# A change to a kernel

A Trainium2 kernel in raw Bass for eight cores. Each change is traced through the code before it is run; then its result is given, and at the end why.

## The inputs

From the reference program:

~~~python
kernel_name = 'mk_recurrent_d1_jaxref_1024_4e6351'
~~~

The reference program's inputs, by name, type and shape, before any split over the cores:

~~~text
L0_attn_x: float32 [2, 8192, 1024]
L0_attn_Wq: float32 [1024, 1024]
L0_attn_bq: float32 [1024]
L0_attn_Wk: float32 [1024, 1024]
L0_attn_bk: float32 [1024]
L0_attn_Wv: float32 [1024, 1024]
L0_attn_bv: float32 [1024]
L0_attn_Wo: float32 [1024, 1024]
L0_attn_bo: float32 [1024]
L0_ffn_W_fc: float32 [4096, 1024]
L0_ffn_ln_w: float32 [4096]
L0_ffn_ln_b: float32 [4096]
L0_ffn_W_proj: float32 [1024, 4096]
~~~

## The kernel

This version passes the check below. Parts that the changes do not touch are left out, as marked.

~~~python
import numpy as np
from contextlib import ExitStack
import ml_dtypes
import concourse.bass as bass
import concourse.mybir as mybir
F32 = mybir.dt.float32
BF16 = mybir.dt.bfloat16
AF = mybir.ActivationFunctionType
ALU = mybir.AluOpType
AXX = mybir.AxisListType.X
D = 1024
HP = 8
FF = 4096
HCN = FF // 128
SEQ = 8192
NG = SEQ // 512
OWN = SEQ // 4
LN_EPS = 1e-5
ABS_EPS = 1e-6
def build():
    nc = bass.Bass("TRN2", target_bir_lowering=False)
    def inp(name, shape, dt=F32):
        return nc.dram_tensor(name, shape, dt, kind="ExternalInput").ap()
    x_kv = inp("x_kv", [SEQ, D])
# ... lines 25 to 27 left out
    Wo = inp("Wo", [D, D])
    bq_c = inp("bq_c", [128, 8])
    bk_c = inp("bk_c", [128, 8])
    bv_c = inp("bv_c", [128, 8])
    bo_r = inp("bo_r", [128, D])
    WfT = inp("WfT", [HCN, 128, D])
    WpT = inp("WpT", [HCN, 128, D])
    lnw_i = inp("lnw", [128, HCN])
    lnb_i = inp("lnb", [128, HCN])
    tabk = inp("tabk", [NG, 128, 4096], BF16)
    tabq = inp("tabq", [4, 128, 4096], BF16)
    ind_i = inp("ind", [128, 128], BF16)
    mask_i = inp("mask", [128, 512], BF16)
    y = nc.dram_tensor("y", [OWN, D], F32, kind="ExternalOutput").ap()
# ... lines 42 to 48 stand in the diff
        return es.enter_context(nc.sbuf_tensor(name, shape, dt))
    S = nc.alloc_semaphore
    identb = sb("identb", [128, 128], BF16)
    ones_f = sb("ones_f", [128, 128])
    epscol = sb("epscol", [128, 1])
    ind16 = sb("ind16", [128, 128], BF16)
    masks = sb("masks", [128, 512], BF16)
    bqc = sb("bqc", [128, 8])
    bkc = sb("bkc", [128, 8])
    bvc = sb("bvc", [128, 8])
    lnwc = sb("lnwc", [128, HCN])
    lnbc = sb("lnbc", [128, HCN])
    uacc = sb("uacc", [16, 4])
    udiag = sb("udiag", [16, 16])
# ... lines 63 to 66 left out
    Q_sb = sb("Q_sb", [128, HP * OWN], BF16)
    psS = [es.enter_context(nc.psum_tensor(f"psS{i}", [128, 1024], F32)) for i in range(2)]
    pb = [es.enter_context(nc.psum_tensor(f"pb{i}", [128, 512], F32)) for i in range(4)]
    esA = ExitStack()
    sbA = lambda name, shape, dt=F32: esA.enter_context(nc.sbuf_tensor(name, shape, dt))
# ... lines 72 to 81 left out
    pbb = sbA("pbb", [128, 1024], BF16)
    kr = [sbA(f"kr{i}", [128, 1024], BF16) for i in range(2)]
    sq = [sbA(f"sq{i}", [128, 1024], BF16) for i in range(2)]
    Vst = [sbA(f"Vst{i}", [128, 8 * 4 * 192], BF16) for i in range(2)]
    gt = [sbA(f"gt{i}", [128, D]) for i in range(2)]
    gjunk = sbA("gjunk", [128, D], BF16)
    bst = sbA("bst", [128, 4 * 2 * 6])
    mv = [sbA(f"mv{i}", [128, 8]) for i in range(2)]
    lnv = sbA("lnv", [128, 4])
    rst = [sbA(f"rst{i}", [128, 4]) for i in range(2)]
    esA.close()
    esW = ExitStack()
    wfc = esW.enter_context(nc.sbuf_tensor("wfc", [128, HCN * D], BF16))
    acc1 = esW.enter_context(nc.sbuf_tensor("acc1", [128, D], F32))
# ... lines 96 to 138 stand in the diff
    q_wv = S("q_wv")
    q_wq = S("q_wq")
    q_x = [S(f"q_x{i}") for i in range(4)]
    s_bst = S("bn_stats_done")
    s_mv = S("mean_var_done")
    s_lnv = S("ln_of_var")
    s_rst = S("rstd_done")
    s_xn = S("x_normed")
    s_tr = S("x_transposed")
    s_xev = S("xnT_copied")
    s_xo = S("own_xnT_kept")
    q_xn = S("q_xn")
    q_tab = [S("q_tab0"), S("q_tab1")]
    s_k = S("qk_projected")
# ... lines 153 to 164 left out
    s_gabs = S("gabs_summed")
    s_gd = S("gamma_dve")
    s_gp = S("gamma_pe")
    s_bd = S("bound_dve")
    s_bp = S("bound_pe")
    s_ba = S("bound_act")
    q_kv = [S(f"q_kv{i}") for i in range(4)]
    s_S = S("scores")
    s_ex = S("exps")
    s_mask = S("masked")
    s_pv = S("pv")
    s_ue = S("unit_copied")
    s_nr = S("unit_norm_steps")
    q_wf = [S("q_wf0"), S("q_wf1")]
# ... lines 179 to 198 stand in the diff
    s_si = S("silu_done")
    s_wo = S("wo_done")
    s_o = S("out_steps")
    q_y = [S("q_y0"), S("q_y1")]
    KU = lambda g, p: 4 * g + 4 * (g // 4) + p
    QU = lambda s, p: 20 * s + 16 + p
    NU = 80
    NST = [16 * s + 16 for s in range(4)]
    UNITS = [(q, s) for q in range(8) for s in range(4)]
    G0 = [0]
    for q, s in UNITS:
        G0.append(G0[-1] + NST[s])
    NSTEP = G0[-1]
    STEPS = [(u, q, s, kc, max(0, kc // 4 - 4 * s)) for u, (q, s) in enumerate(UNITS) for kc in range(NST[s])]
    DIAG = [kc >= 16 * s for (u, q, s, kc, a) in STEPS]
# ... lines 214 to 229 stand in the diff
        e.wait_ge(s_vev, 8 * NG)
        e.wait_ge(s_xo, NG)
        e.wait_ge(s_gabs, 64)
        e.wait_ge(s_uk, 2 * NG)
        e.wait_ge(s_bd, 4)
        e.wait_ge(s_gd, 3)
        e.wait_ge(q_ko[0], 16 * 32)
        e.wait_ge(q_ko[1], 16 * 32)
        e.wait_ge(q_vo[0], 16 * 8)
        e.wait_ge(q_vo[1], 16 * 8)
        e.wait_ge(q_xn, 16 * 4)
# ... lines 241 to 256 stand in the diff
                e.wait_ge(s_xn, 4 * (g - 1) + sub + 1)
            r0 = 512 * g + 128 * sub
            e.dma_start(out=xt[:, sub * D:(sub + 1) * D], in_=x_kv[r0:r0 + 128, :]).then_inc(q_x[sub], 16)
        def load_tab(t):
            s, r = divmod(t, 5)
            if t >= 2:
                e.wait_ge(s_rope, 4 * (t - 1))
            src = tabq[s] if r == 4 else tabk[4 * s + r]
            e.dma_start(out=tab[t % 2][:], in_=src).then_inc(q_tab[t % 2], 16)
        def store_k(g, p):
            n = 4 * g + p
            e.wait_ge(s_rope, KU(g, p) + 1)
            e.dma_start(out=K_dram.rearrange("(r f) p c -> f p r c", f=4)[p][:, :, g * 512:(g + 1) * 512],
                        in_=kr[n % 2][:].rearrange("p (r c) -> p r c", r=2)).then_inc(q_ko[n % 2], 16)
# ... lines 271 to 283 left out
        for g in range(NG):
# ... lines 285 to 287 left out
                load_x(g + 2, 0)
                load_x(g + 2, 1)
            store_k(g, 1)
            if g + 2 < NG:
                load_x(g + 2, 2)
                load_x(g + 2, 3)
            store_k(g, 2)
            store_k(g, 3)
            if t + 2 < 20:
                load_tab(t + 2)
            e.wait_ge(s_vev, 8 * (g + 1))
            e.dma_start(out=V_dram.rearrange("q p (c v) -> p q c v", v=192)[:, :, 4 * g:4 * g + 4, :],
                        in_=Vst[g % 2][:].rearrange("p (q c v) -> p q c v", q=8, c=4)).then_inc(q_vo[g % 2], 16)
# ... lines 301 to 344 stand in the diff
        e.memset(identb[:], 0.0).then_inc(s_const, 1)
        e.wait_ge(s_const, 1)
        e.affine_select(out=identb[:], in_=identb[:], compare_op=ALU.not_equal, fill=1.0, base=0,
                        pattern=[[-1, 128]], channel_multiplier=1)
        e.memset(epscol[:], LN_EPS)
        e.memset(uacc[:], 0.0).then_inc(s_const, 1)
        wv = lambda w: w.rearrange("(c p) n -> p c n", p=128)
        wsv = lambda w: w[:].rearrange("p (c n) -> p c n", c=8)
        for p in range(4):
            e.dma_start(out=wsv(Wk_sb)[:, :, 256 * p:256 * (p + 1)],
                        in_=wv(Wk_p)[:, :, 256 * p:256 * (p + 1)]).then_inc(q_wk[p], 16)
            if p == 0:
                e.dma_start(out=wsv(Wv_sb), in_=wv(Wv)).then_inc(q_wv, 16)
        e.dma_start(out=wsv(Wq_sb), in_=wv(Wq_p)).then_inc(q_wq, 16)
        e.memset(ones_f[:], 1.0)
# ... lines 360 to 367 left out
        for g in range(NG):
            s, k = divmod(g, 4)
# ... lines 370 to 375 left out
            if k == 3:
                e.wait_ge(s_xo, 4 * (s + 1))
                e.dma_start(out=xn_dram[s], in_=xo[s % 2][:]).then_inc(q_xn, 16)
            for j in range(4 * g, 4 * g + 4):
                load_g(j)
        proj_over(e)
        def load_w(j):
            src = WfT[j] if j < 32 else WpT[j - 32]
            e.dma_start(out=wfb[j % 2][:], in_=src).then_inc(q_wf[j % 2], 16)
        e.memset(acc1[:], 0.0)
        e.memset(acc0[:], 0.0).then_inc(s_const, 1)
        load_w(0)
        load_w(1)
        for j in range(64):
            e.wait_ge(s_tern, j + 1)
            if j >= 32:
                e.dma_start(out=wp_dram[j - 32], in_=wpo[j % 2][:]).then_inc(q_wp[j % 2], 16)
# ... lines 393 to 400 stand in the diff
            w = 4 * g + sub
            e.wait_ge(s_xn, w + 1)
            if w >= 2:
                e.wait_ge(s_xev, w - 1)
            for fc in range(8):
                tr = e.transpose(tr_ps[w % 2][:, fc * 128:(fc + 1) * 128], xnb[w % 2][:, fc * 128:(fc + 1) * 128],
                                 identb[:])
            tr.then_inc(s_tr, 1)
        def project_k(g, p):
            u = KU(g, p)
            if p == 0:
                e.wait_ge(s_xev, 4 * (g + 1))
            if g == 0:
# ... lines 414 to 416 left out
            for ab, bank in ((0, kA), (1, kB)):
                for fc in range(8):
                    c = fc * D + 256 * p + 128 * ab
                    mm = e.matmul(bank, Wk_sb[:, c:c + 128], xnT[g % 2][:, fc * 512:(fc + 1) * 512],
                                  start=(fc == 0), stop=(fc == 7))
            mm.then_inc(s_k, 1)
        def project_q(s, p):
# ... lines 424 to 433 left out
            for ab in range(2):
                for fc in range(8):
                    c = fc * D + 256 * p + 128 * ab
                    mm = e.matmul(banks[ab], Wq_sb[:, c:c + 128], xo[s % 2][:, fc * 512:(fc + 1) * 512],
                                  start=(fc == 0), stop=(fc == 7))
            mm.then_inc(s_k, 1)
        def project_v(g, sub):
# ... lines 441 to 447 left out
            for fc in range(8):
                for half, bank in ((0, v0), (1, v1)):
                    mm = e.matmul(bank[:], xnT[g % 2][:, fc * 512 + sub * 128:fc * 512 + (sub + 1) * 128],
                                  Wv_sb[:, fc * D + 512 * half:fc * D + 512 * (half + 1)],
                                  start=(fc == 0), stop=(fc == 7))
            mm.then_inc(s_v, 1)
# ... lines 454 to 461 left out
        for g in range(NG):
            more = g + 1 < NG
# ... lines 464 to 468 left out
            if more:
# ... lines 470 to 474 left out
            if more:
# ... lines 476 to 478 left out
            if more:
                transpose_x(g + 1, 2)
            project_v(g, 2)
            if more:
# ... lines 483 to 500 left out
        e.matmul(pb[2][:, 0:16], ones_f[0:16, :], udiag[:], start=True, stop=True).then_inc(s_bp, 1)
        e.wait_ge(s_gd, 1)
        e.matmul(pb[3][:, 0:2], ones_f[:], gs2[:], start=True, stop=True).then_inc(s_gp, 1)
        proj_over(e)
        def scores(G):
            u, q, s, kc, a = STEPS[G]
            if G >= 2:
                e.wait_ge(s_ex, G - 1)
            if kc % 16 == 0 and kc // 16 == s:
                e.wait_ge(q_kv[s], 32 * (q + 1))
            b = psS[G % 2]
            qc = q * OWN + s * 512
            e.matmul(b[:, 128 * a:512], Ksb[0:64, 128 * kc:128 * (kc + 1)], Q_sb[0:64, qc + 128 * a:qc + 512],
                     start=True, stop=True)
            e.matmul(b[:, 512 + 128 * a:1024], Ksb[64:128, 128 * kc:128 * (kc + 1)],
                     Q_sb[64:128, qc + 128 * a:qc + 512], start=True, stop=True,
                     tile_position=(64, 0)).then_inc(s_S, 1)
        def weigh(G):
            u, q, s, kc, a = STEPS[G]
            if DIAG[G]:
                e.wait_ge(s_mask, NDIAG[G + 1])
            else:
                e.wait_ge(s_ex, G + 1)
            first, last = kc == 0, kc == NST[s] - 1
            if first and u:
                e.wait_ge(s_ue, u)
            P = Pb[G % 3]
# ... lines 528 to 586 stand in the diff
            e.wait_ge(s_mv, 4 * (g + 1))
            if g:
                e.wait_ge(s_rst, g)
            if g >= 2:
                e.wait_ge(s_xn, 4 * (g - 1))
            e.activation(out=lnv[:], in_=mv[g % 2][:].rearrange("p (s k) -> p s k", k=2)[:, :, 1], func=AF.Ln,
                         bias=epscol[:]).then_inc(s_lnv, 1)
            e.wait_ge(s_lnv, g + 1)
            e.activation(out=rst[g % 2][:], in_=lnv[:], func=AF.Exp, scale=-0.5).then_inc(s_rst, 1)
        def copy_x(g, sub):
            w = 4 * g + sub
            e.wait_ge(s_tr, w + 1)
            if sub == 0 and g >= 2:
# ... lines 600 to 602 left out
        def copy_qk(u, p, banks, bias):
# ... lines 604 to 606 left out
            for ab in range(2):
                e.activation(out=kab[u % 2][:, 512 * ab:512 * (ab + 1)], in_=banks[ab], func=AF.Identity,
                             bias=bias[:, 2 * p + ab:2 * p + ab + 1]).then_inc(s_kev, 1)
        def copy_v(g, sub):
# ... lines 611 to 614 left out
            for half, bank in ((0, v0), (1, v1)):
                dst = Vst[g % 2][:].rearrange("p (q c k d) -> p q c k d", q=8, c=4, k=3)
                e.copy(out=dst[:, 4 * half:4 * half + 4, sub, 0:3:2, :],
# ... lines 618 to 628 left out
        for g in range(NG):
            more = g + 1 < NG
            copy_qk(KU(g, 0), 0, (kA, kB), bkc)
            if more:
# ... lines 633 to 636 left out
            if more:
                copy_x(g + 1, 0)
            copy_v(g, 1)
            if more:
# ... lines 641 to 643 left out
            if more:
                copy_x(g + 1, 2)
            copy_v(g, 2)
            if more:
# ... lines 648 to 652 left out
            if g % 4 == 3:
                for p in range(4):
                    copy_qk(QU(g // 4, p), p, (kA, kB) if p % 2 == 0 else (v0[:], v1[:]), bqc)
        e.wait_ge(s_bd, 3)
        e.activation(out=bias8[:], in_=bias8[:], func=AF.Ln).then_inc(s_ba, 1)
        e.wait_ge(s_ba, 1)
        e.activation(out=bias8[:], in_=bias8[:], func=AF.Exp, scale=0.5).then_inc(s_ba, 1)
        proj_over(e)
        for G in range(NSTEP):
            u, q, s, kc, a = STEPS[G]
            e.wait_ge(s_S, G + 1)
            if G >= 3:
                e.wait_ge(s_pv, G - 2)
# ... lines 666 to 688 stand in the diff
            for sub in range(4):
                w = 4 * g + sub
                e.wait_ge(q_x[sub], 16 * (g + 1))
                if w >= 4:
                    e.wait_ge(s_mv, w - 3)
                for hf in range(2):
                    e.bn_stats(out=bst[:, 12 * sub + 6 * hf:12 * sub + 6 * hf + 6],
                               in_=xt[:, sub * D + 512 * hf:sub * D + 512 * (hf + 1)]).then_inc(s_bst, 1)
            for sub in range(4):
                w = 4 * g + sub
                e.wait_ge(s_bst, 2 * w + 2)
                if sub == 0 and g >= 2:
                    e.wait_ge(s_rst, g - 1)
                e.bn_aggr(out=mv[g % 2][:, 2 * sub:2 * sub + 2],
                          in_=bst[:, 12 * sub:12 * sub + 12]).then_inc(s_mv, 1)
        def normalise(g, sub):
# ... lines 705 to 708 left out
            e.tensor_scalar(out=xnb[w % 2][:], in0=xt[:, sub * D:(sub + 1) * D], scalar1=mv[g % 2][:, 2 * sub:2 * sub + 1],
                            scalar2=rst[g % 2][:, sub:sub + 1], op0=ALU.subtract, op1=ALU.mult).then_inc(s_xn, 1)
# ... lines 711 to 735 left out
        def rotate_q(s, p):
            rotate(QU(s, p), p, 5 * s + 4,
                   Q_sb[:].rearrange("p (k f t) -> p f k t", k=2, f=4)[:, p, :, s * 512:(s + 1) * 512])
        def max_k(g):
            e.wait_ge(s_ind, KU(g, 3) + 1)
            e.reduce_max(uacc[:, 2:3], ku[0:16, :], axis=AXX).then_inc(s_uk, 1)
            e.wait_ge(s_uk, 2 * g + 1)
            e.tensor_max(uacc[:, 0:1], uacc[:, 0:1], uacc[:, 2:3]).then_inc(s_uk, 1)
        def max_q(s):
            e.wait_ge(s_ind, QU(s, 3) + 1)
            e.reduce_max(uacc[:, 3:4], qu[0:16, :], axis=AXX).then_inc(s_uq, 1)
            e.wait_ge(s_uq, 2 * s + 1)
            e.tensor_max(uacc[:, 1:2], uacc[:, 1:2], uacc[:, 3:4]).then_inc(s_uq, 1)
        stats(0)
        for sub in range(4):
            normalise(0, sub)
        for g in range(NG):
            more = g + 1 < NG
            if more:
                stats(g + 1)
# ... lines 756 to 758 left out
            if more:
# ... lines 760 to 762 left out
            if more:
# ... lines 764 to 780 left out
        e.reduce_sum(gs2[:], gsum[:].rearrange("p (w j) -> p w j", w=2), axis=AXX).then_inc(s_gd, 1)
        e.wait_ge(s_bp, 1)
        e.reduce_max(bias8[:], pb[2][:, 0:16].rearrange("p (q h) -> p q h", h=2), axis=AXX).then_inc(s_bd, 1)
        e.wait_ge(s_gp, 1)
        e.tensor_scalar(out=thr[:, 0:2], in0=pb[3][:, 0:2], scalar1=0.5 / (D * FF), scalar2=0.5 * ABS_EPS,
                        op0=ALU.mult, op1=ALU.add).then_inc(s_gd, 1)
# ... lines 787 to 791 left out
        def ternary(j):
            w, i = j // 32, j % 2
            hc = j % 32
            e.wait_ge(q_wf[i], 16 * (j // 2 + 1))
            if j:
                e.wait_ge(s_tern, j)
            e.tensor_scalar(out=ta[:], in0=wfb[i][:], scalar1=thr[:, w:w + 1], scalar2=None, op0=ALU.is_gt)
            e.tensor_scalar(out=tb[:], in0=wfb[i][:], scalar1=thr[:, 2 + w:3 + w], scalar2=None,
                            op0=ALU.is_lt).then_inc(s_tn, 1)
            e.wait_ge(s_tn, j + 1 if w == 0 else 32 + 3 * hc + 1)
            if w == 0:
                e.tensor_sub(wfc[:, hc * D:(hc + 1) * D], ta[:], tb[:]).then_inc(s_tern, 1)
            else:
                e.tensor_sub(ta[:], ta[:], tb[:]).then_inc(s_tn, 1)
                if hc == 0:
                    e.wait_ge(s_const, 4)
                if hc >= 2:
                    e.wait_ge(q_wp[i], 16 * (hc // 2))
                e.wait_ge(s_tn, 32 + 3 * hc + 2)
                e.tensor_scalar_mul(wpo[i][:], ta[:], lnwc[:, hc:hc + 1]).then_inc(s_tn, 1)
                e.scalar_tensor_tensor(out=acc0[:], in0=ta[:], scalar=lnbc[:, hc:hc + 1], in1=acc0[:],
                                       op0=ALU.mult, op1=ALU.add)
                e.wait_ge(s_tn, 32 + 3 * hc + 3)
                e.tensor_add(acc1[:], acc1[:], wpo[i][:]).then_inc(s_tern, 1)
        def unit_copy(u):
            e.wait_ge(s_pv, G0[u + 1])
            if u:
                e.wait_ge(s_nr, 12 * u)
            e.tensor_copy(out=rs[0:64, :], in_=cA[64:128, :])
            e.tensor_copy(out=rs[64:128, :], in_=cB[0:64, :])
            e.tensor_copy(out=cx[0:64, :], in_=cA[0:64, :])
            e.tensor_copy(out=cx[64:128, :], in_=cB[64:128, :]).then_inc(s_ue, 1)
        def unit_norm(u, k):
            q, s = UNITS[u]
            c = slice(128 * k, 128 * (k + 1))
            qc = q * OWN + s * 512 + 128 * k
            n = 12 * u + 3 * k
            e.wait_ge(s_ue, u + 1)
            e.reciprocal(out=rs[:, c], in_=rs[:, c]).then_inc(s_nr, 1)
            e.wait_ge(s_nr, n + 1)
# ... lines 832 to 841 stand in the diff
                i = kc % 4
                m = masks[:, 128 * i:128 * (i + 1)].rearrange("p (h t) -> p h t", h=1).broadcast_to([128, 2, 128])
                e.tensor_mul(P, P, m).then_inc(s_mask, 1)
            if u and kc in (3, 5, 7, 9):
                unit_norm(u - 1, (kc - 3) // 2)
            if G in PREP:
                ternary(PREP[G])
# ... lines 849 to 912 stand in the diff
        block.scalar(scalar_program)
        block.vector(vector_program)
        block.gpsimd(gpsimd_program)
    es.close()
    return nc
BF = ml_dtypes.bfloat16
def kv_rows(m):
    rows = []
    for g in range(NG):
        for t in [m] + [i for i in range(4) if i != m]:
            rows.append(np.arange((4 * g + t) * 128, (4 * g + t + 1) * 128))
    return np.concatenate(rows)
def own_rows(m):
    return np.concatenate([np.arange((4 * g + m) * 128, (4 * g + m + 1) * 128) for g in range(NG)])
def eo_perm():
    i = np.arange(D // 2).reshape(4, 1, 128)
    return np.concatenate([2 * i, 2 * i + 1], axis=1).reshape(D)
def rope_tables(pos):
    i = np.arange(D // 2, dtype=np.float32)
    fc = np.power(np.float32(10000.0), -2.0 * i / np.float32(D)).astype(np.float32)
    n = len(pos) // 512
    ang = pos.astype(np.float32)[None, :] * fc[:, None]
    cs = np.stack([np.cos(ang), np.sin(ang)], axis=0).reshape(2, 4, 128, n, 512)
    return np.ascontiguousarray(cs.transpose(3, 2, 1, 0, 4)).reshape(n, 128, 4096).astype(BF)
def prep_core(inp, c):
    b, m = divmod(c, 4)
# ... lines 939 to 951 left out
    return {
        "x_kv": np.ascontiguousarray(x[b][rows]),
# ... lines 954 to 960 left out
        "bo_r": np.ascontiguousarray(np.broadcast_to(f("L0_attn_bo"), (128, D))),
        "WfT": np.ascontiguousarray(Wf.reshape(HCN, 128, 8, 128).transpose(0, 3, 2, 1)).reshape(HCN, 128, D),
        "WpT": np.ascontiguousarray(Wp.T).reshape(HCN, 128, D),
        "lnw": np.ascontiguousarray(f("L0_ffn_ln_w").reshape(HCN, 128).T),
        "lnb": np.ascontiguousarray(f("L0_ffn_ln_b").reshape(HCN, 128).T),
# ... lines 966 to 975 left out
def kernel(**inputs):
# ... lines 977 to 981 left out
    for c in range(8):
        b, m = divmod(c, 4)
        out[b][own_rows(m)] = res.results[c]["y"]
    return out
~~~

## The check

Each version is built for the chip and then run in the instruction-level simulator with its race detector on. The run must end, and the outputs must be finite and agree with the reference within bounds. A version can fail by a data race, a semaphore race, a deadlock, NaN or inf, wrong values, a read of memory that it has not written, or a refusal by the build. The simulator fills memory that was never written with NaN and refuses most reads of bytes that still belong to an earlier tile.

## Change 1, to the kernel above

~~~diff
--- before.py
+++ after.py
@@ -42,7 +42,7 @@
     K_dram = nc.dram_tensor("K_dram", [HP, 128, SEQ], BF16).ap()
     V_dram = nc.dram_tensor("V_dram", [HP, 128, 64 * 192], BF16).ap()
     xn_dram = nc.dram_tensor("xn_dram", [4, 128, 4096], BF16).ap()
-    h_dram = nc.dram_tensor("h_dram", [HCN, 128, OWN], BF16).ap()
+    z_dram = nc.dram_tensor("z_dram", [HCN, 128, OWN], F32).ap()
     wp_dram = nc.dram_tensor("wp_dram", [HCN, 128, D], BF16).ap()
     es = ExitStack()
     def sb(name, shape, dt=F32):
@@ -96,43 +96,41 @@
     acc0 = esW.enter_context(nc.sbuf_tensor("acc0", [128, D], F32))
     esB = ExitStack()
     sbB = lambda name, shape, dt=F32: esB.enter_context(nc.sbuf_tensor(name, shape, dt))
+    xn5 = [sbB(f"xn5{i}", [128, 4096], BF16) for i in range(2)]
+    zst = [sbB(f"zst{i}", [128, 512]) for i in range(4)]
+    wfb = [sbB(f"wfb{i}", [128, D]) for i in range(2)]
+    ta = sbB("ta", [128, D], BF16)
+    tb = sbB("tb", [128, D], BF16)
+    wpo = [sbB(f"wpo{i}", [128, D], BF16) for i in range(2)]
     Ksb = sbB("Ksb", [128, SEQ], BF16)
     Vsb = sbB("Vsb", [128, 64 * 192], BF16)
     Pb = [sbB(f"Pb{i}", [128, 1024], BF16) for i in range(3)]
     rs = sbB("rs", [128, 512])
     cx = sbB("cx", [128, 512])
-    wfb = [sbB(f"wfb{i}", [128, D]) for i in range(2)]
-    ta = sbB("ta", [128, D], BF16)
-    tb = sbB("tb", [128, D], BF16)
-    wpo = [sbB(f"wpo{i}", [128, D], BF16) for i in range(2)]
     esB.close()
-    esC = ExitStack()
-    sbC = lambda name, shape, dt=F32: esC.enter_context(nc.sbuf_tensor(name, shape, dt))
-    wpp = sbC("wpp", [128, HCN * D], BF16)
-    meanc = sbC("meanc", [128, 16])
-    negmu = sbC("negmu", [128, 16])
-    varc = sbC("varc", [128, 16])
-    rstdc = sbC("rstdc", [128, 16])
-    esC1 = ExitStack()
-    sbC1 = lambda name, shape, dt=F32: esC1.enter_context(nc.sbuf_tensor(name, shape, dt))
-    xn5 = [sbC1(f"xn5{i}", [128, 4096], BF16) for i in range(2)]
-    hbuf = [sbC1(f"hbuf{i}", [128, 512], BF16) for i in range(4)]
-    hsq = sbC1("hsq", [128, 512], BF16)
-    has = [sbC1(f"has{i}", [128, 512]) for i in range(2)]
-    haq = [sbC1(f"haq{i}", [128, 512]) for i in range(2)]
-    esC1.close()
-    esC.close()
-    esW.close()
     esD = ExitStack()
     sbD = lambda name, shape, dt=F32: esD.enter_context(nc.sbuf_tensor(name, shape, dt))
+    zb = [sbD(f"zb{i}", [128, D]) for i in range(3)]
     wo_sb = sbD("wo_sb", [128, 8 * D], BF16)
-    hcol = [sbD(f"hcol{i}", [128, HCN * 128], BF16) for i in range(2)]
     bob = sbD("bob", [128, D])
+    t1 = [sbD(f"t1{i}", [128, 512]) for i in range(2)]
+    hT = [sbD(f"hT{i}", [128, HCN * 256], BF16) for i in range(2)]
+    hsq = [sbD(f"hsq{i}", [128, D], BF16) for i in range(2)]
+    hs = sbD("hs", [128, D])
+    hq = sbD("hq", [128, D])
+    hs1 = sbD("hs1", [128, 256])
+    hq1 = sbD("hq1", [128, 256])
     xf = [sbD(f"xf{i}", [128, D]) for i in range(2)]
     out = [sbD(f"out{i}", [128, D]) for i in range(2)]
-    t1 = [sbD(f"t1{i}", [128, 512]) for i in range(2)]
-    gg = [sbD(f"gg{i}", [128, 512]) for i in range(2)]
+    meanc = sbD("meanc", [128, 16])
+    negmu = sbD("negmu", [128, 16])
+    varc = sbD("varc", [128, 16])
+    rstdc = sbD("rstdc", [128, 16])
     esD.close()
+    esW.close()
+    esW2 = ExitStack()
+    wpp = esW2.enter_context(nc.sbuf_tensor("wpp", [128, HCN * D], BF16))
+    esW2.close()
     s_const = S("const_by_gpsimd")
     q_const = S("q_const")
     q_wk = [S(f"q_wk{i}") for i in range(4)]
@@ -179,20 +177,24 @@
     s_tn = S("ternary_steps")
     s_tern = S("ternary_done")
     q_wp = [S("q_wp0"), S("q_wp1")]
+    q_xt = [S("q_xt0"), S("q_xt1")]
+    s_f = S("fc_done")
+    s_zc = S("fc_copied")
+    q_z = [S(f"q_z{i}") for i in range(4)]
     q_w2 = S("q_w2")
     q_wo = S("q_wo")
-    q_xt = [S("q_xt0"), S("q_xt1")]
-    s_f = S("fc_done")
+    q_bo = S("q_bo")
+    q_zb = [S(f"q_zb{i}") for i in range(3)]
     s_gelu = S("gelu_done")
-    s_hs = S("h_stat_steps")
+    s_hsq = S("h_squared")
+    s_ha = S("h_added")
+    s_hqa = S("h2_added")
+    s_hr = S("h_sums_folded")
     s_cp = S("c_rows_pe")
     s_cc = S("c_rows_copied")
     s_st = S("h_stats_pe")
     s_sd = S("h_stats_dve")
     s_sa = S("h_stats_act")
-    q_h = [S(f"q_h{i}") for i in range(4)]
-    q_bo = S("q_bo")
-    q_c = [S("q_c0"), S("q_c1")]
     q_f = [S("q_f0"), S("q_f1")]
     s_pj = S("proj_done")
     s_t = S("t_steps")
@@ -214,16 +216,22 @@
     NDIAG = [0]
     for d in DIAG:
         NDIAG.append(NDIAG[-1] + d)
-    PREP = {}
-    for q in range(8):
-        for k, (s, kc) in enumerate(((1, 2), (1, 10), (2, 2), (2, 12), (2, 22), (3, 2), (3, 16), (3, 30))):
-            PREP[G0[4 * q + s] + kc] = 8 * q + k
+    PREP = {4 + 8 * j: j for j in range(32)}
+    PREP.update({324 + 18 * j: 32 + j for j in range(32)})
+    FILL0, FILL1 = 64, 1168
+    SLOTS = [(4 - a) + 1 if FILL0 <= G < FILL1 else 0 for G, (u, q, s, kc, a) in enumerate(STEPS)]
+    FILL = [8 * 4 * HCN * sum(SLOTS[:G]) // sum(SLOTS) for G in range(NSTEP + 1)]
+    FDONE = [next(G for G in range(NSTEP) if FILL[G + 1] >= 8 * n + 8) for n in range(4 * HCN)]
+    BLOCKS_AT = {G: [n for n in range(4 * HCN) if FDONE[n] == G] for G in set(FDONE)}
+    FREE_AT = {G0[4 * q + 3] + 16 * r + 15: (q + 1, r) for q in range(7) for r in range(4)}
     tr_ps = [psS[0][:, 0:512].bitcast(BF16), psS[0][:, 512:1024].bitcast(BF16)]
     kA, kB = psS[1][:, 0:512], psS[1][:, 512:1024]
     v0, v1 = pb[0], pb[1]
     ku, qu = pb[2], pb[3]
     cA, cB = pb[0], pb[1]
-    fps = [pb[2][:, 0:512], pb[3][:, 0:512], psS[0][:, 0:512], psS[0][:, 512:1024]]
+    fps = [pb[2], pb[3]]
+    cps = [psS[0][:, 0:512], psS[0][:, 512:1024]]
+    stp = pb[0]
     wop = [psS[1][:, 0:512], psS[1][:, 512:1024]]
     def proj_over(e):
         e.wait_ge(s_ind, NU)
@@ -241,16 +249,15 @@
     def attn_over(e):
         e.wait_ge(s_pv, NSTEP)
         e.wait_ge(s_nr, 12 * 32)
+    def ffn1_over(e):
+        e.wait_ge(s_f, 4 * HCN)
+        e.wait_ge(s_zc, 4 * HCN)
+        for i in range(4):
+            e.wait_ge(q_z[i], 16 * HCN)
+    def prep_over(e):
         e.wait_ge(s_tern, 64)
         e.wait_ge(q_wp[0], 16 * 16)
         e.wait_ge(q_wp[1], 16 * 16)
-    def ffn1_over(e):
-        e.wait_ge(s_f, 4 * HCN)
-        e.wait_ge(s_hs, 3 * 4 * HCN)
-        e.wait_ge(s_sd, 4)
-        e.wait_ge(s_sa, 2)
-        for i in range(4):
-            e.wait_ge(q_h[i], 16 * HCN)
     def sync_program(e):
         def load_x(g, sub):
             if g:
@@ -301,44 +308,43 @@
             if g % 4 == 3 and t + 3 < 20:
                 load_tab(t + 3)
         proj_over(e)
-        for q in range(8):
-            for r in range(4):
-                if q:
-                    e.wait_ge(s_pv, G0[4 * (q - 1) + 3] + 16 * r + 16)
-                e.dma_start(out=Ksb[:, 2048 * r:2048 * (r + 1)],
-                            in_=K_dram[q, :, 2048 * r:2048 * (r + 1)]).then_inc(q_kv[r], 16)
-                e.dma_start(out=Vsb[:, 16 * 192 * r:16 * 192 * (r + 1)],
-                            in_=V_dram[q, :, 16 * 192 * r:16 * 192 * (r + 1)]).then_inc(q_kv[r], 16)
+        e.dma_start(out=xn5[0][:], in_=xn_dram[0]).then_inc(q_xt[0], 16)
+        e.dma_start(out=xn5[1][:], in_=xn_dram[1]).then_inc(q_xt[1], 16)
+        def load_kv(q, r):
+            e.dma_start(out=Ksb[:, 2048 * r:2048 * (r + 1)],
+                        in_=K_dram[q, :, 2048 * r:2048 * (r + 1)]).then_inc(q_kv[r], 16)
+            e.dma_start(out=Vsb[:, 16 * 192 * r:16 * 192 * (r + 1)],
+                        in_=V_dram[q, :, 16 * 192 * r:16 * 192 * (r + 1)]).then_inc(q_kv[r], 16)
+        for r in range(4):
+            load_kv(0, r)
+        for G in range(NSTEP):
+            for n in BLOCKS_AT.get(G, []):
+                tt, hc = divmod(n, HCN)
+                e.wait_ge(s_zc, n + 1)
+                e.dma_start(out=z_dram[hc, :, tt * 512:(tt + 1) * 512], in_=zst[n % 4][:]).then_inc(q_z[n % 4], 16)
+                if hc == HCN - 1 and tt + 2 < 4:
+                    e.wait_ge(s_f, n + 1)
+                    e.dma_start(out=xn5[tt % 2][:], in_=xn_dram[tt + 2]).then_inc(q_xt[tt % 2], 16)
+            if G in FREE_AT:
+                e.wait_ge(s_pv, G + 1)
+                load_kv(*FREE_AT[G])
+        ffn1_over(e)
+        prep_over(e)
+        for i in range(8):
+            e.dma_start(out=wpp[:].rearrange("p (c n) -> p c n", c=HCN)[:, 4 * i:4 * i + 4, :],
+                        in_=wp_dram.rearrange("c p n -> p c n")[:, 4 * i:4 * i + 4, :]).then_inc(q_w2, 16)
+        def load_xf(tc):
+            if tc >= 2:
+                e.wait_ge(s_o, 8 * (tc - 1))
+            e.dma_start(out=xf[tc % 2][:], in_=x_kv[tc * 512:tc * 512 + 128, :]).then_inc(q_f[tc % 2], 16)
         attn_over(e)
-        for tt in range(4):
-            if tt < 2:
-                e.dma_start(out=xn5[tt][:], in_=xn_dram[tt]).then_inc(q_xt[tt], 16)
-        e.dma_start(out=wpp[:].rearrange("p (c n) -> p c n", c=HCN),
-                    in_=wp_dram.rearrange("c p n -> p c n")).then_inc(q_w2, 16)
-        for n in range(4 * HCN):
-            tt, hc = divmod(n, HCN)
-            e.wait_ge(s_gelu, n + 1)
-            e.dma_start(out=h_dram[hc, :, tt * 512:(tt + 1) * 512], in_=hbuf[n % 4][:]).then_inc(q_h[n % 4], 16)
-            if hc == HCN - 1 and tt + 2 < 4:
-                e.wait_ge(s_f, n + 1)
-                e.dma_start(out=xn5[tt % 2][:], in_=xn_dram[tt + 2]).then_inc(q_xt[tt % 2], 16)
-        ffn1_over(e)
-        def load_tok(tc):
-            if tc >= 2:
-                e.wait_ge(s_pj, 2 * (tc - 1))
-            e.dma_start(out=hcol[tc % 2][:].rearrange("p (c t) -> p c t", c=HCN),
-                        in_=h_dram[:, :, tc * 128:(tc + 1) * 128].rearrange("c p t -> p c t")).then_inc(q_c[tc % 2], 16)
-            if tc >= 2:
-                e.wait_ge(s_o, 6 * (tc - 1))
-            e.dma_start(out=xf[tc % 2][:], in_=x_kv[tc * 512:tc * 512 + 128, :]).then_inc(q_f[tc % 2], 16)
-        load_tok(0)
-        e.dma_start(out=bob[:], in_=bo_r).then_inc(q_bo, 16)
-        load_tok(1)
+        load_xf(0)
+        load_xf(1)
         for tc in range(16):
-            e.wait_ge(s_o, 6 * (tc + 1))
+            e.wait_ge(s_o, 8 * (tc + 1))
             e.dma_start(out=y[tc * 128:(tc + 1) * 128, :], in_=out[tc % 2][:]).then_inc(q_y[tc % 2], 16)
             if tc + 2 < 16:
-                load_tok(tc + 2)
+                load_xf(tc + 2)
         e.wait_ge(q_y[0], 16 * 8)
         e.wait_ge(q_y[1], 16 * 8)
     def gpsimd_program(e):
@@ -393,8 +399,32 @@
             if j + 2 < 64:
                 load_w(j + 2)
         ffn1_over(e)
+        prep_over(e)
         e.dma_start(out=wo_sb[:].rearrange("p (c n) -> p c n", c=8),
                     in_=Wo.rearrange("(c p) n -> p c n", p=128)).then_inc(q_wo, 16)
+        e.dma_start(out=bob[:], in_=bo_r).then_inc(q_bo, 16)
+        def load_z(k):
+            b, i = divmod(k, 8)
+            if k >= 3:
+                e.wait_ge(s_gelu, k - 2)
+            e.dma_start(out=zb[k % 3][:].rearrange("p (c t) -> p c t", c=4),
+                        in_=z_dram.rearrange("c p t -> p c t")[:, 4 * i:4 * i + 4, 256 * b:256 * (b + 1)]
+                        ).then_inc(q_zb[k % 3], 16)
+        for k in range(3):
+            load_z(k)
+        e.wait_ge(s_pv, NSTEP)
+        for k in range(64):
+            b = k // 8
+            if k + 3 < 64:
+                load_z(k + 3)
+            e.wait_ge(s_hsq, k + 1)
+            if k % 8 == 0:
+                if b:
+                    e.wait_ge(s_hr, 2 * b)
+                e.tensor_copy(out=hq[:], in_=hsq[k % 2][:]).then_inc(s_hqa, 1)
+            else:
+                e.wait_ge(s_hqa, k)
+                e.tensor_add(hq[:], hq[:], hsq[k % 2][:]).then_inc(s_hqa, 1)
     def tensor_program(e):
         e.wait_ge(s_const, 2)
         def transpose_x(g, sub):
@@ -528,59 +558,86 @@
             e.matmul(cA[:, 128 * a:512], Vsb[:, 192 * kc:192 * kc + 128], P[:, 128 * a:512], start=first, stop=last)
             e.matmul(cB[:, 128 * a:512], Vsb[:, 192 * kc + 64:192 * kc + 192], P[:, 512 + 128 * a:1024],
                      start=first, stop=last).then_inc(s_pv, 1)
+        def ffn_in(k):
+            n, fc = divmod(k, 8)
+            tt, hc = divmod(n, HCN)
+            if fc == 0:
+                if hc == 0:
+                    e.wait_ge(q_xt[tt % 2], 16 * (tt // 2 + 1))
+                if tt == 0:
+                    e.wait_ge(s_tern, hc + 1)
+                if n >= 2:
+                    e.wait_ge(s_zc, n - 1)
+            mm = e.matmul(fps[n % 2][:], wfc[:, hc * D + fc * 128:hc * D + (fc + 1) * 128],
+                          xn5[tt % 2][:, fc * 512:(fc + 1) * 512], start=(fc == 0), stop=(fc == 7))
+            if fc == 7:
+                mm.then_inc(s_f, 1)
         for G in range(NSTEP + 2):
             if G < NSTEP:
                 scores(G)
+                for k in range(FILL[G], FILL[G + 1]):
+                    ffn_in(k)
             if G >= 2:
                 weigh(G - 2)
-        attn_over(e)
+        e.wait_ge(s_ex, NSTEP)
+        prep_over(e)
         for i, a in enumerate((acc1, acc1, acc0, acc0)):
-            e.matmul(fps[i], ones_f[:], a[:, 512 * (i % 2):512 * (i % 2) + 512], start=True, stop=True).then_inc(s_cp, 1)
-        def stats(tt):
-            e.wait_ge(s_hs, 3 * HCN * (tt + 1))
-            for k in range(4):
-                e.matmul(pb[0][:, 4 * tt + k:4 * tt + k + 1], has[tt % 2][:, 128 * k:128 * (k + 1)], ones_f[:, 0:1],
+            if i >= 2:
+                e.wait_ge(s_cc, i - 1)
+            e.matmul(cps[i % 2], ones_f[:], a[:, 512 * (i % 2):512 * (i % 2) + 512],
+                     start=True, stop=True).then_inc(s_cp, 1)
+        def out_proj(k):
+            tc, half = divmod(k, 2)
+            if k == 0:
+                e.wait_ge(q_wo, 16)
+            if k % 8 == 0:
+                e.wait_ge(s_nr, 12 * (28 + tc // 4 + 1))
+            if k >= 2:
+                e.wait_ge(s_o, 4 * (k - 2) + 2)
+            for cc in range(8):
+                mm = e.matmul(wop[half], Q_sb[:, cc * OWN + tc * 128:cc * OWN + (tc + 1) * 128],
+                              wo_sb[:, cc * D + half * 512:cc * D + (half + 1) * 512],
+                              start=(cc == 0), stop=(cc == 7))
+            mm.then_inc(s_wo, 1)
+        def ffn_out(k):
+            tc, half = divmod(k, 2)
+            b = tc // 2
+            if k == 0:
+                e.wait_ge(q_w2, 16 * 8)
+                e.wait_ge(s_zc, 4 * HCN)
+            if k >= 2:
+                e.wait_ge(s_t, 2 * k - 3)
+            for hc in range(HCN):
+                if k % 4 == 0 and hc % 4 == 0:
+                    e.wait_ge(s_gelu, 8 * b + hc // 4 + 1)
+                c = hc * 256 + (tc % 2) * 128
+                mm = e.matmul(fps[half][:], hT[b % 2][:, c:c + 128],
+                              wpp[:, hc * D + half * 512:hc * D + (half + 1) * 512],
+                              start=(hc == 0), stop=(hc == HCN - 1))
+            mm.then_inc(s_pj, 1)
+        def stats(b):
+            e.wait_ge(s_hr, 2 * (b + 1))
+            if b == 0:
+                e.wait_ge(s_ue, 32)
+            else:
+                e.wait_ge(s_sd, 4 * b)
+            for t in range(2):
+                e.matmul(stp[:, 2 * b + t:2 * b + t + 1], hs1[:, 128 * t:128 * (t + 1)], ones_f[:, 0:1],
                          start=True, stop=True)
-                mm = e.matmul(pb[1][:, 4 * tt + k:4 * tt + k + 1], haq[tt % 2][:, 128 * k:128 * (k + 1)],
-                              ones_f[:, 0:1], start=True, stop=True)
+                mm = e.matmul(stp[:, 16 + 2 * b + t:17 + 2 * b + t], hq1[:, 128 * t:128 * (t + 1)], ones_f[:, 0:1],
+                              start=True, stop=True)
             mm.then_inc(s_st, 1)
-        for n in range(4 * HCN):
-            tt, hc = divmod(n, HCN)
-            if hc == 0:
-                e.wait_ge(q_xt[tt % 2], 16 * (tt // 2 + 1))
-            if n < 4:
-                e.wait_ge(s_cc, n + 1)
-            else:
-                e.wait_ge(s_gelu, n - 3)
-            for fc in range(8):
-                mm = e.matmul(fps[n % 4], wfc[:, hc * D + fc * 128:hc * D + (fc + 1) * 128],
-                              xn5[tt % 2][:, fc * 512:(fc + 1) * 512], start=(fc == 0), stop=(fc == 7))
-            mm.then_inc(s_f, 1)
-            if tt and hc == 3:
-                stats(tt - 1)
-        stats(3)
-        ffn1_over(e)
-        e.wait_ge(q_w2, 16)
+        out_proj(0)
+        out_proj(1)
         for tc in range(16):
-            e.wait_ge(q_c[tc % 2], 16 * (tc // 2 + 1))
-            for half in range(2):
-                k = 2 * tc + half
-                if k >= 2:
-                    e.wait_ge(s_t, 2 * k - 3)
-                for hc in range(HCN):
-                    mm = e.matmul(fps[half], hcol[tc % 2][:, hc * 128:(hc + 1) * 128],
-                                  wpp[:, hc * D + half * 512:hc * D + (half + 1) * 512],
-                                  start=(hc == 0), stop=(hc == HCN - 1))
-                mm.then_inc(s_pj, 1)
-                if k == 0:
-                    e.wait_ge(q_wo, 16)
-                if k >= 2:
-                    e.wait_ge(s_o, 3 * (k - 2) + 1)
-                for cc in range(8):
-                    mm = e.matmul(wop[half], Q_sb[:, cc * OWN + tc * 128:cc * OWN + (tc + 1) * 128],
-                                  wo_sb[:, cc * D + half * 512:cc * D + (half + 1) * 512],
-                                  start=(cc == 0), stop=(cc == 7))
-                mm.then_inc(s_wo, 1)
+            ffn_out(2 * tc)
+            if tc % 2 == 0:
+                stats(tc // 2)
+            if tc:
+                out_proj(2 * tc)
+            ffn_out(2 * tc + 1)
+            if tc:
+                out_proj(2 * tc + 1)
     def scalar_program(e):
         e.wait_ge(s_const, 2)
         def rstd(g):
@@ -666,23 +723,56 @@
             e.activation(out=Pb[G % 3][:].rearrange("p (h t) -> p h t", h=2)[:, :, 128 * a:512],
                          in_=psS[G % 2][:].rearrange("p (h t) -> p h t", h=2)[:, :, 128 * a:512],
                          func=AF.Exp, scale=0.125, bias=bias8[:, q:q + 1]).then_inc(s_ex, 1)
-        attn_over(e)
-        for n in range(4 * HCN):
-            e.wait_ge(s_f, n + 1)
-            if n >= 4:
-                e.wait_ge(q_h[n % 4], 16 * (n // 4))
-                e.wait_ge(s_hs, 3 * (n - 3))
-            e.activation(out=hbuf[n % 4][:], in_=fps[n % 4], func=AF.Gelu).then_inc(s_gelu, 1)
-        e.wait_ge(s_sd, 4)
-        e.activation(out=varc[:], in_=varc[:], func=AF.Ln, bias=epscol[:]).then_inc(s_sa, 1)
-        e.wait_ge(s_sa, 1)
-        e.activation(out=rstdc[:], in_=varc[:], func=AF.Exp, scale=-0.5).then_inc(s_sa, 1)
-        ffn1_over(e)
-        for k in range(32):
+        def gelu(k):
+            b, i = divmod(k, 8)
+            h = hT[b % 2][:, 1024 * i:1024 * (i + 1)]
+            e.wait_ge(q_zb[k % 3], 16 * (k // 3 + 1))
+            if i == 0 and b >= 2:
+                e.wait_ge(s_pj, 4 * (b - 1))
+                e.wait_ge(s_ha, 8 * (b - 1))
+            e.activation(out=h, in_=zb[k % 3][:], func=AF.Gelu).then_inc(s_gelu, 1)
+            if k == 0:
+                e.wait_ge(s_pv, NSTEP)
+            if k >= 2:
+                e.wait_ge(s_hqa, k - 1)
+            e.wait_ge(s_gelu, k + 1)
+            e.activation(out=hsq[k % 2][:], in_=h, func=AF.Square).then_inc(s_hsq, 1)
+        def rstd_h(b):
+            e.wait_ge(s_sd, 4 * (b + 1))
+            e.activation(out=varc[:, 2 * b:2 * b + 2], in_=varc[:, 2 * b:2 * b + 2], func=AF.Ln,
+                         bias=epscol[:]).then_inc(s_sa, 1)
+            e.wait_ge(s_sa, 2 * b + 1)
+            e.activation(out=rstdc[:, 2 * b:2 * b + 2], in_=varc[:, 2 * b:2 * b + 2], func=AF.Exp,
+                         scale=-0.5).then_inc(s_sa, 1)
+        def gate(k):
+            tc, half = divmod(k, 2)
             e.wait_ge(s_t, 2 * k + 2)
-            if k >= 2:
-                e.wait_ge(s_o, 3 * (k - 2) + 2)
-            e.activation(out=gg[k % 2][:], in_=t1[k % 2][:], func=AF.Silu).then_inc(s_si, 1)
+            if half == 0 and tc >= 2:
+                e.wait_ge(q_y[tc % 2], 16 * (tc // 2))
+            e.activation(out=out[tc % 2][:, 512 * half:512 * (half + 1)], in_=t1[k % 2][:], func=AF.Tanh,
+                         scale=0.5).then_inc(s_si, 1)
+        for k in range(8):
+            gelu(k)
+        e.wait_ge(s_nr, 12 * 32)
+        for b in range(8):
+            more = b + 1 < 8
+            if more:
+                gelu(8 * b + 8)
+                gelu(8 * b + 9)
+            rstd_h(b)
+            if more:
+                gelu(8 * b + 10)
+                gelu(8 * b + 11)
+            gate(4 * b)
+            if more:
+                gelu(8 * b + 12)
+                gelu(8 * b + 13)
+            gate(4 * b + 1)
+            if more:
+                gelu(8 * b + 14)
+                gelu(8 * b + 15)
+            gate(4 * b + 2)
+            gate(4 * b + 3)
     def vector_program(e):
         e.wait_ge(s_const, 2)
         def stats(g):
@@ -832,10 +922,17 @@
             e.tensor_mul(cx[:, c], cx[:, c], rs[:, c]).then_inc(s_nr, 1)
             e.wait_ge(s_nr, n + 2)
             e.tensor_scalar_add(Q_sb[:, qc:qc + 128], cx[:, c], bvc[:, q:q + 1]).then_inc(s_nr, 1)
+        def ffn_copy(n):
+            e.wait_ge(s_f, n + 1)
+            if n >= 4:
+                e.wait_ge(q_z[n % 4], 16 * (n // 4))
+            e.tensor_copy(out=zst[n % 4][:], in_=fps[n % 2][:]).then_inc(s_zc, 1)
         for G in range(NSTEP):
             u, q, s, kc, a = STEPS[G]
             if kc == 0 and u:
                 unit_copy(u - 1)
+            for n in BLOCKS_AT.get(G, []):
+                ffn_copy(n)
             if DIAG[G]:
                 e.wait_ge(s_ex, G + 1)
                 P = Pb[G % 3][:].rearrange("p (h t) -> p h t", h=2)[:, :, 128 * a:128 * (a + 1)]
@@ -849,64 +946,96 @@
         unit_copy(31)
         for k in range(4):
             unit_norm(31, k)
-        attn_over(e)
         for i, d in enumerate((acc1, acc1, acc0, acc0)):
             e.wait_ge(s_cp, i + 1)
-            e.tensor_copy(out=d[:, 512 * (i % 2):512 * (i % 2) + 512], in_=fps[i]).then_inc(s_cc, 1)
-        for n in range(4 * HCN):
-            tt, hc = divmod(n, HCN)
-            e.wait_ge(s_gelu, n + 1)
-            if n:
-                e.wait_ge(s_hs, 3 * n)
-            if hc == 0 and tt >= 2:
-                e.wait_ge(s_st, tt - 1)
-            h, hs, hq = hbuf[n % 4], has[tt % 2], haq[tt % 2]
-            e.tensor_mul(hsq[:], h[:], h[:]).then_inc(s_hs, 1)
-            if hc == 0:
-                e.tensor_copy(out=hs[:], in_=h[:]).then_inc(s_hs, 1)
-                e.wait_ge(s_hs, 3 * n + 1)
-                e.tensor_copy(out=hq[:], in_=hsq[:]).then_inc(s_hs, 1)
+            e.tensor_copy(out=d[:, 512 * (i % 2):512 * (i % 2) + 512], in_=cps[i % 2]).then_inc(s_cc, 1)
+        e.wait_ge(q_bo, 16)
+        def add_h(k):
+            b, i = divmod(k, 8)
+            h = hT[b % 2][:, 1024 * i:1024 * (i + 1)]
+            e.wait_ge(s_gelu, k + 1)
+            if i == 0:
+                if b:
+                    e.wait_ge(s_hr, 2 * b)
+                e.tensor_copy(out=hs[:], in_=h).then_inc(s_ha, 1)
             else:
-                e.tensor_add(hs[:], hs[:], h[:]).then_inc(s_hs, 1)
-                e.wait_ge(s_hs, 3 * n + 1)
-                e.tensor_add(hq[:], hq[:], hsq[:]).then_inc(s_hs, 1)
-        e.wait_ge(s_st, 4)
-        e.tensor_scalar_mul(meanc[:], pb[0][:, 0:16], 1.0 / FF).then_inc(s_sd, 1)
-        e.wait_ge(s_sd, 1)
-        e.tensor_scalar_mul(negmu[:], meanc[:], -1.0).then_inc(s_sd, 1)
-        e.tensor_mul(meanc[:], meanc[:], meanc[:]).then_inc(s_sd, 1)
-        e.wait_ge(s_sd, 3)
-        e.scalar_tensor_tensor(out=varc[:], in0=pb[1][:, 0:16], scalar=1.0 / FF, in1=meanc[:],
-                               op0=ALU.mult, op1=ALU.subtract).then_inc(s_sd, 1)
-        ffn1_over(e)
-        e.wait_ge(q_bo, 16)
+                e.wait_ge(s_ha, k)
+                e.tensor_add(hs[:], hs[:], h).then_inc(s_ha, 1)
+        def fold(b):
+            e.wait_ge(s_ha, 8 * (b + 1))
+            if b:
+                e.wait_ge(s_st, b)
+            e.reduce_sum(hs1[:], hs[:].rearrange("p (c t) -> p t c", c=4), axis=AXX).then_inc(s_hr, 1)
+            e.wait_ge(s_hqa, 8 * (b + 1))
+            e.reduce_sum(hq1[:], hq[:].rearrange("p (c t) -> p t c", c=4), axis=AXX).then_inc(s_hr, 1)
+        def h_stats(b):
+            c = slice(2 * b, 2 * b + 2)
+            e.wait_ge(s_st, b + 1)
+            e.tensor_scalar_mul(meanc[:, c], stp[:, 2 * b:2 * b + 2], 1.0 / FF).then_inc(s_sd, 1)
+            e.wait_ge(s_sd, 4 * b + 1)
+            e.tensor_scalar_mul(negmu[:, c], meanc[:, c], -1.0).then_inc(s_sd, 1)
+            e.tensor_mul(meanc[:, c], meanc[:, c], meanc[:, c]).then_inc(s_sd, 1)
+            e.wait_ge(s_sd, 4 * b + 3)
+            e.scalar_tensor_tensor(out=varc[:, c], in0=stp[:, 16 + 2 * b:18 + 2 * b], scalar=1.0 / FF,
+                                   in1=meanc[:, c], op0=ALU.mult, op1=ALU.subtract).then_inc(s_sd, 1)
         def gate_in(k):
             tc, half = divmod(k, 2)
             c = slice(512 * half, 512 * (half + 1))
+            t = t1[k % 2]
             e.wait_ge(s_pj, k + 1)
+            if k % 4 == 0:
+                e.wait_ge(s_sa, 2 * (tc // 2 + 1))
             if k >= 2:
-                e.wait_ge(s_si, k - 1)
-            e.scalar_tensor_tensor(out=t1[k % 2][:], in0=acc1[:, c], scalar=negmu[:, tc:tc + 1], in1=fps[half],
+                e.wait_ge(s_o, 4 * (k - 1))
+            e.scalar_tensor_tensor(out=t[:], in0=acc1[:, c], scalar=negmu[:, tc:tc + 1], in1=fps[half][:],
                                    op0=ALU.mult, op1=ALU.add).then_inc(s_t, 1)
             e.wait_ge(s_t, 2 * k + 1)
-            e.scalar_tensor_tensor(out=t1[k % 2][:], in0=t1[k % 2][:], scalar=rstdc[:, tc:tc + 1], in1=acc0[:, c],
+            e.scalar_tensor_tensor(out=t[:], in0=t[:], scalar=rstdc[:, tc:tc + 1], in1=acc0[:, c],
                                    op0=ALU.mult, op1=ALU.add).then_inc(s_t, 1)
-        for k in range(32):
+        def gate_out(k):
             tc, half = divmod(k, 2)
             c = slice(512 * half, 512 * (half + 1))
-            o = out[tc % 2]
-            gate_in(k)
+            o, t = out[tc % 2], t1[k % 2]
+            e.wait_ge(s_si, k + 1)
+            e.scalar_tensor_tensor(out=o[:, c], in0=o[:, c], scalar=1.0, in1=t[:],
+                                   op0=ALU.add, op1=ALU.mult).then_inc(s_o, 1)
             e.wait_ge(s_wo, k + 1)
-            if half == 0 and tc >= 2:
-                e.wait_ge(q_y[tc % 2], 16 * (tc // 2))
-            e.tensor_add(o[:, c], wop[half], bob[:, c]).then_inc(s_o, 1)
-            e.wait_ge(s_si, k + 1)
-            e.wait_ge(s_o, 3 * k + 1)
-            e.tensor_mul(o[:, c], o[:, c], gg[k % 2][:]).then_inc(s_o, 1)
-            e.wait_ge(s_o, 3 * k + 2)
+            e.wait_ge(s_o, 4 * k + 1)
+            e.tensor_add(t[:], wop[half], bob[:, c]).then_inc(s_o, 1)
+            e.wait_ge(s_o, 4 * k + 2)
+            e.tensor_mul(o[:, c], o[:, c], t[:]).then_inc(s_o, 1)
             if half == 0:
                 e.wait_ge(q_f[tc % 2], 16 * (tc // 2 + 1))
-            e.tensor_add(o[:, c], o[:, c], xf[tc % 2][:, c]).then_inc(s_o, 1)
+            e.wait_ge(s_o, 4 * k + 3)
+            e.scalar_tensor_tensor(out=o[:, c], in0=o[:, c], scalar=0.5, in1=xf[tc % 2][:, c],
+                                   op0=ALU.mult, op1=ALU.add).then_inc(s_o, 1)
+        for k in range(8):
+            add_h(k)
+        fold(0)
+        for b in range(8):
+            more = b + 1 < 8
+            if more:
+                add_h(8 * b + 8)
+                add_h(8 * b + 9)
+            h_stats(b)
+            if more:
+                add_h(8 * b + 10)
+                add_h(8 * b + 11)
+            gate_in(4 * b)
+            if more:
+                add_h(8 * b + 12)
+                add_h(8 * b + 13)
+            gate_out(4 * b)
+            gate_in(4 * b + 1)
+            if more:
+                add_h(8 * b + 14)
+                add_h(8 * b + 15)
+                fold(b + 1)
+            gate_out(4 * b + 1)
+            gate_in(4 * b + 2)
+            gate_out(4 * b + 2)
+            gate_in(4 * b + 3)
+            gate_out(4 * b + 3)
     with nc.Block() as block:
         block.sync(sync_program)
         block.tensor(tensor_program)
~~~

### Trace

1. The diff in order.
 - `h_dram` becomes `z_dram`, F32.
 - SBUF: `esB` is reordered and gains `xn5` and `zst`. `esD` now opens above `acc0` while `esW` is still open. `wpp` sits alone at the base of `esW`.
 - Semaphores: `q_zb`, `s_zc`, `s_hsq`, `s_ha`, `s_hqa`, `s_hr` are new.
 - Schedules: `PREP`, `FILL`, `FDONE`, `BLOCKS_AT`, `FREE_AT`. PSUM: `fps`=pb2/pb3, `cps`=psS0 halves, `stp`=pb0, `wop`=psS1 halves.
 - sync: K/V loads interleave with z stores; `wpp` comes in eight DMAs.
 - gpsimd: `load_z` and the `hq` sums.
 - tensor: `ffn_in` inside attention, then `out_proj`, `ffn_out`, `stats`.
 - scalar: `gelu`, `rstd_h`, `gate`.
 - vector: `ffn_copy`, `add_h`, `fold`, `h_stats`, `gate_in`, `gate_out`.

2. Space. Offsets in bytes after `acc0`. esB: xn5 0–16384, zst –24576, wfb –32768, ta/tb –36864, wpo –40960, Ksb –57344, Vsb –81920, Pb –88064, rs –90112, cx –92160. esD: zb 0–12288, wo_sb –28672, bob –32768, t1 –36864, hT –69632, hsq –73728, hs –77824, hq –81920, hs1/hq1 –83968, xf –92160, out –100352, four columns –100608. Adding wfc 65536, acc 8192 and Q_sb 32768 gives 207104. Printed constants are about 2528 with 32-byte rounding. The four left-out lines probably hold gsum, gs2, thr and bias8, about 352. The total is near 209984 against about 208 KiB. It fits with about 3 KB spare, subject to those unseen lines.

3. Schedule sums. `NSTEP`=1280. A unit s has 5·16s+56 slots, 704 per q. Steps 0–63 drop 272 and steps from 1168 drop 512, so the total is 4848, or 37.9 slots per block. `FILL[1280]`=1024 exactly, so `next(...)` finds block 127. PREP keys 4..252 and 324..882 do not collide.
 Does `ffn_in` wait on a ternary that comes later? At G=160, 432 slots give 11 blocks; ternary(19) is due by step 156. At G=320, 30 blocks are done; all 32 ternaries were issued by 252. `e.wait_ge(s_tern, hc + 1)` is thus always on earlier vector work.

4. Deadlock at a unit edge? At G0[u] the vector engine stops in `unit_copy(u-1)` for `s_pv` ≥ G0[u], met by weigh(G0[u]-1) in tensor iteration G0[u]+1. Before that, tensor may start block n in iterations G0[u] or G0[u]+1 and wait `s_zc` ≥ n-1, i.e. copy n-2. Block n-1 takes at least about seven steps, so FDONE[n-2] lies before G0[u] and its copy is already issued. `ffn_copy(n)` at G needs tensor iteration G's fill, which precedes weigh(G-2) and needs no mask of G. No cycle.

5. Sync. Stores wait `s_zc`, n+1. A copy waits `q_z[n % 4]` at 16·(n//4), the store four blocks back. `FREE_AT` for q=0, r=0 is G0[3]+15=111, waiting `s_pv` ≥ 112, after the last use of quarter 0. For r=3 it is the last step of the unit; the next scores wait `q_kv[s]` at 32(q+1). `xn5` reload of tt=2 waits `s_f` ≥ 32, and its user waits `q_xt[0]` ≥ 32. Each counter's next increments are issued only after the preceding wait was needed. These close.

6. PSUM in attention. Block n overwrites `fps[n % 2]` after copy n-2. cA/cB use pb0/pb1, scores psS; eight banks in total. pb2/pb3 were last read for bias and thr, covered by `s_bd` 4 and `s_gd` 3 in `proj_over`. The two start groups alternate in separate banks, so no zero region clears an open group.

7. Overlays at the end of attention.
 - `zb`, `wo_sb`, `bob` cover xn5, zst, wfb: gpsimd runs `ffn1_over` (s_f 128, q_z 512 each) and `prep_over` first.
 - `wpp` covers exactly wfc: same waits on sync.
 - gelu(0) writes 36864–38912 before its `s_pv` wait. That is wpo0 only, not Ksb; the `q_zb[0]` wait carries `prep_over` from gpsimd. gelu(1) and `hsq` come after `e.wait_ge(s_pv, NSTEP)`.
 - hs/hs1/hq1 follow the vector engine's unit_copy(31); `hq` follows gpsimd's own `s_pv` wait. `xf` over Pb/rs/cx follows `attn_over`.

8. Column sums. `s_ex` ≥ 1280 frees psS0. Matmul i=2 waits `s_cc` 1, i=3 waits 2. Nothing waits `s_cc` 3 and 4, though vector later reads acc0. Is that read stale? The Trainium skill's VectorE page warns that a same-engine read right after a write can be stale, and that a semaphore or one intervening DVE op removes it. Eight `add_h` and a fold intervene, and add_h(1) waits on `s_ha` 1, incremented by a later vector op than the copies. The read in gate_in is not adjacent; this closes.

9. z path. zb holds (c4,t256); `h` at 1024·i gives (4i+c)·256+t, matching `c = hc * 256 + (tc % 2) * 128`. load_z(k) waits `s_gelu` k-2, i.e. gelu(k-3). hT reuse at b=2 waits `s_pj` 4 (ffn_out 0..3) and `s_ha` 8; the Square reads precede through `s_hqa`. hsq[k%2] waits `s_hqa` k-1. `hq` restarts after `s_hr` 2b, and the fold waited `s_hqa` 8(b+1). GpSimd touches only SBUF here.

10. Statistics. Each stats(b) writes columns 2b, 2b+1 and 16+2b, 17+2b of pb0. b=0 waits `s_ue` 32; later b waits `s_sd` 4b, so no PE write meets the vector read. First flags clear bits, not data, and none of these accumulates. hs1 is rewritten after `s_st` b. In h_stats, PSUM supplies one input only, and varc waits 4b+3.

11. Tail order, b=0: scalar gelu 0–7, then 8, 9, rstd_h(0) waiting `s_sd` 4. Vector reaches h_stats(0) after add_h(9), satisfied by those gelus; tensor stats(0) needs fold(0), earlier. gate_in(0) waits `s_pj` 1 and `s_sa` 2. gate(0) needs `s_t` 2, then gelu 12/13 feed add_h(12), after gate_in(0). gate_in(1) precedes add_h(14); gate(1) precedes gelu(14). Consistent.
 Middle, b=1: gelu(16) waits `s_pj` 4; ffn_out(3) needs `s_t` 3, and out_proj(2) before it needs `s_o` 2. ffn_out(4) needs `s_t` 5; out_proj(4) needs `s_o` 10 from gate_out(2). All are earlier vector work. gpsimd issues load_z(k+3) before its `s_hr` wait, so gelu is not starved. The last block (`more` false) only drops gelus, adds and the fold.

12. Gate arithmetic. Tanh(t/2) goes to `out`; (o+1)·t, times (wop+bob), times 0.5, plus xf: silu(t)=0.5·t·(1+tanh(t/2)), so the value is right. t1 is reused for wop+bob only after `s_o` 4k+1, and gate_in(k+2) waits 4(k+1). `out` reuse waits `q_y`; `s_o` is four per half, matching sync's 8(tc+1). wop release `4 * (k - 2) + 2` is the second step, its reader. q_w2 waits 128 for eight DMAs.

13. No fault is found. The riskiest access is gelu(0)'s write before attention ends; it lands in wpo0, closed by the `q_zb[0]` wait behind `prep_over`. The acc0 read without an `s_cc` wait is next, closed by the later `s_ha` waits. Space rests on about 3 KB and a few unseen small buffers. The forecast is a pass.

Verdict before the run: it passes the check (chance of passing: 84 in 100).

### Result

The version passed the check. It also gave the right result on a Trainium2 chip.

## Why change 1 passed

A near version deadlocked:

~~~text
DeadlockException: Deadlock detected!
simulate(): machine quiescent with 5 timeline(s) still parked — deadlock:
  Core 0: SP waits for DVE, DVE waits for ACT, ACT waits for SP.
  Core 0: SP is stuck at I-783 (EventSemaphore, just before kernel.py:359): out_steps (Sem191) is 0 and must be >= 8. DVE I-24566 (TensorScalarPtr, kernel.py:999) would add 1, but comes 7 instructions after I-24559, where DVE is stuck; 127 more instructions would add to it.
[cut]
~~~

From that version to this one (the hunks that bear on the fault; one other is left out):

~~~diff
--- before.py
+++ after.py
@@ -334,26 +334,12 @@
             e.dma_start(out=wpp[:].rearrange("p (c n) -> p c n", c=HCN)[:, 4 * i:4 * i + 4, :],
                         in_=wp_dram.rearrange("c p n -> p c n")[:, 4 * i:4 * i + 4, :]).then_inc(q_w2, 16)
-        def load_z(k):
-            b, i = divmod(k, 8)
-            if k >= 3:
-                e.wait_ge(s_gelu, k - 2)
-            e.dma_start(out=zb[k % 3][:].rearrange("p (c t) -> p c t", c=4),
-                        in_=z_dram.rearrange("c p t -> p c t")[:, 4 * i:4 * i + 4, 256 * b:256 * (b + 1)]
-                        ).then_inc(q_zb[k % 3], 16)
         def load_xf(tc):
             if tc >= 2:
                 e.wait_ge(s_o, 8 * (tc - 1))
             e.dma_start(out=xf[tc % 2][:], in_=x_kv[tc * 512:tc * 512 + 128, :]).then_inc(q_f[tc % 2], 16)
-        for k in range(3):
-            load_z(k)
         attn_over(e)
         load_xf(0)
         load_xf(1)
-        for k in range(3, 8):
-            load_z(k)
         for tc in range(16):
-            if tc < 14:
-                for k in range(8 + 4 * tc, 12 + 4 * tc):
-                    load_z(k)
             e.wait_ge(s_o, 8 * (tc + 1))
             e.dma_start(out=y[tc * 128:(tc + 1) * 128, :], in_=out[tc % 2][:]).then_inc(q_y[tc % 2], 16)
@@ -418,7 +404,18 @@
                     in_=Wo.rearrange("(c p) n -> p c n", p=128)).then_inc(q_wo, 16)
         e.dma_start(out=bob[:], in_=bo_r).then_inc(q_bo, 16)
+        def load_z(k):
+            b, i = divmod(k, 8)
+            if k >= 3:
+                e.wait_ge(s_gelu, k - 2)
+            e.dma_start(out=zb[k % 3][:].rearrange("p (c t) -> p c t", c=4),
+                        in_=z_dram.rearrange("c p t -> p c t")[:, 4 * i:4 * i + 4, 256 * b:256 * (b + 1)]
+                        ).then_inc(q_zb[k % 3], 16)
+        for k in range(3):
+            load_z(k)
         e.wait_ge(s_pv, NSTEP)
         for k in range(64):
             b = k // 8
+            if k + 3 < 64:
+                load_z(k + 3)
             e.wait_ge(s_hsq, k + 1)
             if k % 8 == 0:
~~~

The change could most easily break in the tail. DVE now runs `add_h(8*b + 12)` to `add_h(8*b + 15)` between `gate_in(4 * b)` and `gate_out(4 * b + 1)`, so `s_o` reaches 8 only after gelus 12 to 15.

In the near version SP loaded z slices 8 to 11 and then waited `e.wait_ge(s_o, 8 * (tc + 1))`; slice 12 came only at `tc` 1. The message has ACT waiting for SP, and SP had already issued every slice up to 11, so ACT stood in `gelu(12)` at its `q_zb[0]` wait (80), and DVE in `add_h(12)` at its `s_gelu` wait. From that wait to `gate_out(0)`'s first `s_o` increment is seven instructions, as I-24559 to I-24566; that one and 127 more make 4·32 = 128. This is the printed SP, DVE, ACT cycle.

Here GpSimd issues `load_z(k + 3)` before `e.wait_ge(s_hsq, k + 1)`. `load_z(12)` goes out at k = 9. Its own wait is `s_gelu` 10, and the last waits ahead of it in that queue, `s_hsq` 9 and `s_hr` 2, need no `s_o` either. The rule comes from the code and the message: a load must not queue behind a wait for a counter value that cannot be reached without that load. The hunk that is left out is not shown here; the printed cycle names only SP, DVE and ACT.

The trace in hindsight. Step 11 decided it: it walked the gelu, `add_h` and gate order and noted that `load_z(k+3)` precedes the `s_hr` wait, "so gelu is not starved".

Step 3 is false at "At G=320, 30 blocks are done": the slots are 432 + 704 = 1136, and 1136·1024 // 4848 = 239, so 29 blocks are done and the 30th lacks one matmul. The conclusion stands, since ternary 31 is issued at step 252.

Step 2 guessed the left-out buffers ("probably hold"); the build settles that they fit. The pass and the chip run also bear out the `acc0` read of step 8 for this run.

To carry over. When loads feeding a software pipeline share a queue with output stores, check that no load needed for the next stage stands behind a wait on a counter which that stage must first raise.
